# A change to a kernel

A Trainium2 kernel in raw Bass. Each change is traced through the code before it is run; then its result is given, and at the end why.

## The inputs

From the reference program:

~~~python
kernel_name = 'mk_pixart_seq_d1_seqx_r2_222b25'
~~~

The reference program's inputs, by name, type and shape:

~~~text
x: float32 [16, 256, 512]
cond_1024: float32 [16, 512]
ctx_1024: float32 [16, 256, 512]
L0_xcond_ln1_w: float32 [1024, 512]
L0_xcond_ln1_b: float32 [1024]
L0_xcond_ln2_w: float32 [1024, 512]
L0_xcond_ln2_b: float32 [1024]
L0_xcond_ln3_w: float32 [1024, 512]
L0_xcond_ln3_b: float32 [1024]
L0_xcond_qkv_w: float32 [1536, 512]
L0_xcond_sa_out_w: float32 [512, 512]
L0_xcond_q_w: float32 [512, 512]
L0_xcond_k_w: float32 [512, 512]
L0_xcond_v_w: float32 [512, 512]
L0_xcond_ca_out_w: float32 [512, 512]
L0_xcond_ffn_w1: float32 [2048, 512]
L0_xcond_ffn_b1: float32 [2048]
L0_xcond_ffn_w2: float32 [512, 2048]
L0_xcond_ffn_b2: float32 [512]
~~~

## The kernel

This version passes the check below. Parts that the changes do not touch are left out, as marked.

~~~python
from contextlib import ExitStack
import concourse.bass as bass
import numpy as np
from concourse import mybir
F32 = mybir.dt.float32
F32R = mybir.dt.float32r
ACT = mybir.ActivationFunctionType
ALU = mybir.AluOpType
AX = mybir.AxisListType
P = 128
EPS = 1e-5
ROPE_BASE = 10000.0
MATS = "qkvo"
KC = 4
T = 2
LAG = 8
def stage_order(B):
    N = 2 * B
    places = {}
    def put(place, *step):
        places.setdefault(place, []).append(step)
    def weight_rows(place, rows, gap):
        for n, row in enumerate(rows):
            if n < 4:
                put(place, "w_load", *row)
        for n, row in enumerate(rows):
            put(place + gap * (n + 1), "w_split", *row)
            if n + 4 < len(rows):
                put(place + gap * (n + 1), "w_load", *rows[n + 4])
    def layer_rows(layer, m):
        return [(layer, m, c) for c in range(KC)]
    def spread(first, count, units):
        last = {}
        for n, unit in enumerate(units):
            place = first + n * count // len(units)
            put(place, *unit)
            last[unit[:4]] = place
        return last
    def project(m, i, t):
        return [("project", m, i, t, c) for c in range(KC)]
    def turns(last):
        for step, place in last.items():
            put(place + 5, "rope_high", *step[1:])
            put(place + 7, "rope_low", *step[1:])
            put(place + 7, "spill", *step[1:])
    def shares(*stretches):
        last = {}
        for first, count, units in stretches:
            last.update(spread(first, count, units))
        return last
    for i in range(-1, N):
        p, ahead = 48 * i, i + 2
        if 0 <= i < 4:
            n, h = 1 + i // 2, i % 2
            for c in range(KC):
                put(p + 20 if i == 0 else p - 14, "mod_load", n, h, c)
            for k, kind in enumerate(("mod", "mod_copy", "mod_turn", "mod_add")):
                put(p + 30 + k, kind, n, h)
        if ahead < N + 2:
            put(p - 13, "stats", ahead, 0)
            put(p - 5, "stats", ahead, 1)
            put(p - 4, "norm", ahead)
            put(p + 1, "scale", ahead, 0)
            put(p + 5, "scale", ahead, 1)
            x_place = p + (31 if ahead == B else 16)
            for half in range(2):
                put(x_place + 3 * half, "turn_x", ahead, half)
                put(x_place + 2 + 3 * half, "x_high", ahead, half)
                put(x_place + 4 + 3 * half, "x_low", ahead, half)
        if ahead < N:
            if ahead >= B:
                put(p - 10, "ctx_load", ahead)
                put(p + 6, "ctx_split", ahead)
            k, q, v = (project(m, ahead, 0) + project(m, ahead, 1) for m in "kqv")
            if ahead < B:
                turns(shares((p + 29, 6, k[:4]), (p + 45, 7, k[4:])))
                spread(p + 66, 11, v)
            else:
                turns(spread(p + 18, 11, k))
                if ahead == B:
                    spread(p + 45, 7, v)
                else:
                    shares((p + 29, 6, v[:4]), (p + 45, 7, v[4:]))
            turns(spread(p + 52, 14, q))
        if i >= 1:
            put(p + 20, "res_load", i - 1)
            spread(p + 36, 9, [("project", "o", i - 1, t, c) for cs in (range(KC - 1), (KC - 1,)) for t in range(T) for c in cs])
            put(p + 47, "store", i - 1)
        if i == B - 2:
            weight_rows(p + 6, layer_rows(1, "k"), 2)
            weight_rows(p + 30, layer_rows(1, "v"), 2)
            weight_rows(p + 38, layer_rows(1, "q"), 2)
        if i == B:
            weight_rows(p + 45, layer_rows(1, "o"), 2)
        if i == N - 2:
            weight_rows(p - 14, [("ffn", k % (3 * KC), 0) for k in range(KC, 4 * KC)], 4)
    for G in range(2 * N):
        for half in range(2):
            put(24 * G + 12 * half + 10, "max_split", G, half)
            put(24 * G + 12 * half + 19, "max_turn", G, half)
            put(24 * G + 12 * half + 20, "max_copy", G, half)
        if G:
            put(24 * G - 20, "stack", "k", G)
            put(24 * G - 17, "stack", "q", G)
    for quad in range(4 * N):
        place = 3 * (4 * quad + LAG + 5) + 2
        for n, kind in enumerate(("mix", "invert", "divide", "o_split", "o_low")):
            put(place + 2 * n, kind, quad)
    rows = {m: layer_rows(0, m) for m in MATS}
    for c, row in enumerate(rows["o"]):
        put(4 * c + 4, "w_split", *row)
    yield ("pick",)
    for h in range(2):
        yield ("mod_load", 0, h, None)
    for row in rows["k"]:
        yield ("w_load", *row)
    for t in range(T):
        yield ("stats", 0, t)
    yield ("norm", 0)
    for t in range(T):
        yield ("scale", 0, t)
    for h in range(2):
        for kind in ("mod", "mod_copy", "mod_turn", "mod_add"):
            yield (kind, 0, h)
    for half in range(2):
        yield ("turn_x", 0, half)
    def split(m, cs, after=None):
        for c in cs:
            yield ("w_split", *rows[m][c])
            if after:
                yield ("w_load", *rows[after][c])
    def rotated(m, t):
        for kind in ("rope_high", "rope_low", "spill"):
            yield (kind, m, 0, t)
        if t == 0:
            yield ("stack", m, 0)
    yield ("x_high", 0, 0)
    yield ("x_low", 0, 0)
    yield from split("k", (0, 1), "q")
    yield ("x_high", 0, 1)
    yield ("x_low", 0, 1)
    yield from split("k", (2, 3), "q")
    early = [step for place in sorted(places) if place < -24 for step in places.pop(place)]
    turns_of_x = ("turn_x", "x_high", "x_low")
    yield from (step for step in early if step[0] not in turns_of_x)
    yield from project("k", 0, 0)
    yield from split("q", (0, 1), "v")
    yield from rotated("k", 0)
    yield from (step for step in early if step[0] in turns_of_x)
    yield from project("k", 0, 1)
    yield from split("q", (2, 3), "v")
    yield from rotated("k", 1)
    for t in range(T):
        yield from project("q", 0, t)
        yield from split("v", (2 * t, 2 * t + 1), "o")
        yield from rotated("q", t)
    yield ("b1_load",)
    for place in sorted(place for place in places if place < 0):
        yield from places.pop(place)
    for t in range(T):
        yield from project("v", 0, t)
    HEADS = 16 * N
    for n in range(HEADS + LAG + 6):
        for part in range(3):
            if part == 0 and n < HEADS:
                yield ("scores", n)
            if part == 1 and n >= LAG and n - LAG < HEADS:
                yield ("weigh", n - LAG)
            for step in places.pop(3 * n + part, ()):
                yield step
    assert not places, places
    yield ("res_load", N - 1)
    for t in range(T):
        yield from project("o", N - 1, t)
    yield ("store", N - 1)
def block_kernel(nc, x, condT, ctxT, lnT, lnb, attnT, w1T, b1, w2T, b2, cos, sin, pick, ident_in, x1, x2, out):
    B, L, D = x.shape
    H = 2 * pick.shape[1]
    HD = D // H
    HALF = HD // 2
    F = b1.shape[1] * P
    HG = H // 2
    FC = F // P
    ROWS = 3 * HD
    OH = 4
    MROWS = ROWS + 2 * OH
    N_ITEMS = 2 * B
    EARLY = 3 * KC
    order = list(stage_order(B))
    kinds = {}
    nth = {}
    for step in order:
        kinds[step[0]] = kinds.get(step[0], 0) + 1
        nth[step] = kinds[step[0]]
    products, raw_turn = {}, {}
    for step in order:
        if step[0] == "project" and step[4] == KC - 1:
            products[step[1:4]] = len(products) + 1
    ropes = {}
    for m, i, t in products:
        if m in "qk":
            ropes[m, i, t] = len(ropes) + 1
    values, sums = {}, {}
    for m, i, t in products:
        if m == "v":
            values[i, t] = len(values) + 1
        if m == "o":
            sums[i, t] = len(sums) + 1
    NW = 4
    slot_loads, turn = [0] * NW, 0
    for step in order:
        if step[0] == "w_load":
            slot = turn % NW
            turn += 1
        elif step[0] == "mod_load" and step[1]:
            slot = step[3]
        else:
            continue
        slot_loads[slot] += 1
        raw_turn[step] = (slot, slot_loads[slot])
    raw_before, held = {}, {}
    for step in order:
        if step in raw_turn:
            slot = raw_turn[step][0]
            raw_before[step] = held.get(slot)
            held[slot] = step
    bank_users = []
    for step in order:
        if step[0] == "turn_x":
            bank_users.append(step)
        elif (step[0] == "project" and step[4] == 0) or step[0] in ("mod", "mod_turn"):
            bank_users.append(step)
    bank_turn = {step: n for n, step in enumerate(bank_users)}
    NB = 3
    score_users = [step for step in order if step[0] in ("scores", "weigh", "max_turn")]
    score_turn = {step: n for n, step in enumerate(score_users)}
    NS = 4
    with ExitStack() as whole:
        turned = {m: nc.dram_tensor(f"{m}_turned", (2, D, 2, L), F32, kind="Internal").ap() for m in "qk"}
        def sem(name):
            return whole.enter_context(nc.semaphore(name))
        def keep(name, shape, dt=F32):
            return whole.enter_context(nc.sbuf_tensor(name, shape, dt))
        ident = keep("ident", [P, P])
        gb = keep("gb", [P, 3, 2 * KC, B])
        neg_half = keep("neg_half", [P, 4])
        w_hi, w_lo = (keep(f"w_{part}", [P, 4 * KC, D], F32R) for part in ("hi", "lo"))
        xx_hi, xx_lo = (keep(f"xx_{part}", [P, 2, KC, L], F32R) for part in ("hi", "lo"))
        res = keep("res", [P, T, D])
        b1_sb = keep("b1_sb", [P, F // P])
        x_out, b1_in = sem("x_out"), sem("b1_in")
        def hidden_row(k):
            c = k // 2
            if k % 2 == 0:
                return w1T[:, c * P:(c + 1) * P].rearrange("(k p) f -> p k f", p=P)
            return w2T[c * P:(c + 1) * P, :]
        def hidden_view(k, raw):
            return raw.rearrange("p (k f) -> p k f", k=KC) if k % 2 == 0 else raw
        w_split = sem("w_split")
        with ExitStack() as stage:
            def sb(name, shape, dt=F32):
                return stage.enter_context(nc.sbuf_tensor(name, shape, dt))
            w_raw = sb("w_raw", [P, NW, D])
            ln_b = sb("ln_b", [P, 3, 2 * KC])
            cond_sb = sb("cond_sb", [P, (KC + 1) * B])
            cos_sb = sb("cos_sb", [P, L])
            pick_sb = sb("pick_sb", [P, OH])
            sin_sb = sb("sin_sb", [P, 2, L])
            xn = sb("xn", [P, T, D])
            stats = sb("stats", [P, T, 6])
            mv = sb("mv", [P, T, 2])
            rstd_in = sb("rstd_in", [P, T])
            rstd = sb("rstd", [P, T])
            xT = sb("xT", [P, KC, L])
            (x_hi, ctx_hi), (x_lo, ctx_lo) = ([both[:, n, :, :] for n in range(2)] for both in (xx_hi, xx_lo))
            rope_c = [sb(f"rope_c{n}", [P, 2, L]) for n in range(2)]
            rope_s = sb("rope_s", [P, 2, L])
            NT = 2
            rot_hi, rot_lo = (sb(f"rot_{part}", [P, NT, 2, L], F32R) for part in ("hi", "lo"))
            NG = 3
            qT = sb("qT", [MROWS, NG, HG, L], F32R)
            kT = sb("kT", [MROWS, NG, HG, L], F32R)
            NV = 3
            v_sb = [sb(f"v_sb{n}", [P, T, D]) for n in range(NV)]
            neg_max = [sb(f"neg_max{n}", [P, T, HG]) for n in range(2)]
            max_parts = sb("max_parts", [P, T, MROWS])
            NP = 6
            prob = sb("prob", [P, NP, T, L])
            sums_sb = sb("sums_sb", [P, NP, L])
            ones = sb("ones", [P, HD])
            o_sb = sb("o_sb", [P, L])
            o_hi = sb("o_hi", [P, KC, L], F32R)
            o_lo = sb("o_lo", [P, KC, L], F32R)
            def psum(name, n):
                return stage.enter_context(nc.psum_tensor(name, [P, n, 512], F32))
            ps_s = psum("ps_s", NS)
# ... lines 297 to 308 left out
            STACKS = {"q": 2, "k": 3}
# ... lines 310 to 325 left out
            def by_halves(w, row, m):
                if m not in ("q", "k"):
                    return w[:, row, :]
                return w[:, row, :].rearrange("p (s h d) -> p h s d", s=2, d=HALF)
            def bank(step):
                return bank_turn[step] % NB
# ... lines 332 to 348 left out
            def score_bank(step):
                return score_turn[step] % NS
            def scores_left(step):
                n = score_turn[step] - NS
                if n < 0:
                    return None
                old = score_users[n]
                return {"scores": max_done, "weigh": exp_done, "max_turn": maxes_copied}[old[0]], nth[old]
            def sides(m, i):
                if m == "o":
                    return o_hi, o_lo
                if i < B and i % 2 == 0 or B <= i < N_ITEMS and m in "kv" or i == N_ITEMS + 1:
                    return ctx_hi, ctx_lo
                return x_hi, x_lo
            def x_users(i):
                before = i - 2 if i < B or i > N_ITEMS else i - 1
                readers = "qkv" if before < B else "q" if i <= N_ITEMS else "kv"
                return max(products[m, before, t] for m in readers for t in range(T))
            def raw_left(step):
                old = raw_before[step]
                if old is None:
                    return None
                if old[0] == "w_load":
                    return w_split, nth["w_split", *old[1:]]
                return mod_turned, nth["mod_turn", *old[1:3]]
            def x_ready(m, i, c):
                if m == "o":
                    return o_lo_done, KC * i + c + 1
                half = c // 2
                if m in "kv" and i >= B:
                    return ctx_low_done, 2 * (i - B) + half + 1
                return x_low_done, nth["x_low", i, half]
            def last_use(m, layer, c):
                return nth["project", m, layer * B + B - 1, 1, c]
            def rot_free(n):
                m, i, t = list(ropes)[n - 1 - NT]
                return spilled[m][t], 32 * (i + 1)
            def attention_tensor(eng):
                for step in order:
# ... lines 388 to 394 left out
                    if kind == "mod":
# ... lines 396 to 399 left out
                        for c in range(KC):
                            if n:
                                slot, loads = raw_turn["mod_load", n, h, c]
                                eng.wait_ge(raw_in[slot], 16 * loads)
                                row = w_raw[:, slot, :]
                            else:
                                eng.wait_ge(first_in[h][c // 2], 16)
                                row = first_mods[h][c]
# ... lines 408 to 427 left out
                    elif kind == "project":
# ... lines 429 to 435 left out
                        for j, (a, w) in enumerate(((hi, w_hi), (hi, w_lo), (lo, w_hi))):
# ... lines 437 to 440 left out
                            for s in range(2):
                                ins = eng.matmul(ps_g[:, b, s * L:(s + 1) * L], w[:, row, (T * s + t) * P:(T * s + t + 1) * P], a[:, c, :],
                                                 start=c == 0 and j == 0 and s == 0, stop=c == KC - 1 and j == 2, skip_group_check=True)
                        ins.then_inc(product_done if c == KC - 1 else rows_used, 1)
                    elif kind == "scores":
                        n = step[1]
# ... lines 447 to 494 left out
            def attention_scalar(eng):
# ... lines 496 to 502 left out
                for step in order:
                    kind = step[0]
                    if kind == "w_split":
                        layer, m, c = step[1:]
                        slot, loads = raw_turn["w_load", layer, m, c]
                        row = m if layer == "ffn" else MATS.index(m) * KC + c
                        eng.wait_ge(raw_in[slot], 16 * loads)
                        if layer == 1:
                            used = nth["project", m, B - 1, 1, c] - products[m, B - 1, 1]
                            if c == KC - 1:
                                eng.wait_ge(product_done, products[m, B - 1, 1])
                            else:
                                eng.wait_ge(rows_used, used + 1)
                        if layer == "ffn":
                            eng.wait_ge(product_done, products[MATS[m // KC], 2 * B - 1, 1])
                        eng.activation(by_halves(w_hi, row, m), w_raw[:, slot, :], ACT.Copy).then_inc(w_hi_done, 1)
# ... lines 519 to 524 left out
                    elif kind == "turn_x":
# ... lines 526 to 530 left out
                        if i and half == 0:
                            if i < B or i >= N_ITEMS:
                                eng.wait_ge(x_low_done, nth["x_low", i - 1, 1])
                            else:
                                eng.wait_ge(ctx_low_done, 2 * (i - B + 1))
                        eng.wait_ge(x_turned, nth[step])
                        for c in range(2):
                            k = 2 * half + c
                            ins = eng.activation(xT[:, k, :], ps_g[:, bank(step), c * L:(c + 1) * L], ACT.Identity,
                                                 bias=gb[:, layer, KC + k, b:b + 1], scale=gb[:, layer, k, b:b + 1])
                        ins.then_inc(x_full, 1)
                    elif kind == "x_high":
# ... lines 543 to 548 left out
                    elif kind == "ctx_split":
                        i = step[1]
                        eng.wait_ge(ctx_in, 16 * (i - B + 1))
                        before, readers = (i - 1, "kv") if i > B else (i - 2, "qkv")
                        eng.wait_ge(product_done, max(products[m, before, t] for m in readers for t in range(T)))
                        for half in range(2):
# ... lines 555 to 578 left out
                    elif kind == "weigh":
# ... lines 580 to 583 left out
                        eng.activation(prob[:, n % NP, :, :].rearrange("p t l -> p (t l)"), ps_s[:, score_bank(step), :], ACT.Exp,
                                       scale=HD ** -0.5).then_inc(exp_done, 1)
                    elif kind == "invert":
                        quad = step[1]
# ... lines 588 to 591 left out
                        eng.wait_ge(log_done, quad + 1)
                        eng.activation(o_sb[:, :], o_sb[:, :], ACT.Exp, scale=-1.0).then_inc(den_inverted, 1)
                    elif kind == "o_split":
                        quad = step[1]
# ... lines 596 to 600 left out
            def attention_vector(eng):
# ... lines 602 to 604 left out
                for step in order:
                    kind = step[0]
                    if kind == "stats":
                        i, t = step[1:]
                        eng.wait_ge(x_in, 16 * (i + 1))
                        if i:
                            eng.wait_ge(norm_means, T * i)
                        eng.bn_stats(stats[:, t, :], xn[:, t, :]).then_inc(norm_stats, 1)
                    elif kind == "norm":
                        i = step[1]
                        eng.wait_ge(norm_stats, T * (i + 1))
                        if i:
                            eng.wait_ge(x_normed, T * i)
                        for t in range(T):
                            eng.bn_aggr(mv[:, t, :], stats[:, t, :]).then_inc(norm_means, 1)
                        eng.wait_ge(norm_means, T * (i + 1))
                        if i:
                            eng.wait_ge(rstd_done, i)
                        eng.tensor_scalar(rstd_in[:, :], mv[:, :, 1], EPS, None, ALU.add).then_inc(norm_var, 1)
                    elif kind == "scale":
                        i, t = step[1:]
                        eng.wait_ge(rstd_done, i + 1)
                        eng.tensor_scalar(xn[:, t, :], xn[:, t, :], mv[:, t, 0:1], rstd[:, t:t + 1],
                                          ALU.subtract, ALU.mult).then_inc(x_normed, 1)
                    elif kind == "mod_add":
# ... lines 630 to 636 left out
                        for c in range(KC):
                            if c:
                                eng.wait_ge(mod_added, KC * (nth[step] - 1) + c)
                            ins = eng.tensor_tensor(mine, of_chunk[:, c, :, 0:B], mine if c else before, ALU.add)
                            ins.then_inc(mod_added, 1)
                        if h == 0:
                            eng.wait_ge(mod_added, KC * nth[step])
                            eng.tensor_scalar(mine, mine, 1.0, None, ALU.add).then_inc(gb_ready, 1)
                    elif kind == "w_split":
                        layer, m, c = step[1:]
                        slot = raw_turn["w_load", layer, m, c][0]
                        row = m if layer == "ffn" else MATS.index(m) * KC + c
                        eng.wait_ge(w_hi_done, nth[step])
                        eng.tensor_tensor(by_halves(w_lo, row, m), w_raw[:, slot, :], by_halves(w_hi, row, m).bitcast(F32),
# ... lines 651 to 710 left out
            def attention_gpsimd(eng):
                eng.memset(ones[:, :], 1.0).then_inc(ones_set, 1)
                eng.wait_ge(constants_set, 1)
                for step in order:
                    kind = step[0]
                    if kind == "norm":
                        i = step[1]
                        eng.wait_ge(norm_var, i + 1)
# ... lines 719 to 751 left out
            def attention_sync(eng):
                def load_x(i):
                    layer, b = divmod(i, B)
                    if i:
                        eng.wait_ge(x_turned, nth["turn_x", i - 1, 1])
                    if layer:
                        eng.wait_ge(x_out, 16 * (i - B + 1))
                    eng.dma_start(xn[:, :, :], (x, x1, x2)[layer][b].rearrange("(t p) d -> p t d", p=P)).then_inc(x_in, 16)
                load_x(0)
                eng.dma_start(cond_sb[:, 0:KC * B].rearrange("p (c b) -> p c b", b=B), condT.rearrange("(c p) b -> p c b", p=P)).then_inc(small_in["cond"], 16)
                for step in order:
# ... lines 763 to 765 left out
                    elif kind == "mod_load":
                        n, h, c = step[1:]
                        source = lnT[n, :, h * D:(h + 1) * D].rearrange("(c p) d -> p c d", p=P)
                        if n == 0:
                            for part in range(2):
                                row = prob_row[:, 2 * (2 * h + part) * D:2 * (2 * h + part + 1) * D] if 2 * h + part < 3 else sums_row[:, 0:2 * D]
                                eng.dma_start(row.rearrange("p (c d) -> p c d", d=D), source[:, 2 * part:2 * part + 2, :]).then_inc(first_in[h][part], 16)
                            continue
# ... lines 774 to 777 left out
                    elif kind == "w_load":
                        layer, m, c = step[1:]
                        slot = raw_turn[step][0]
                        if left := raw_left(step):
                            eng.wait_ge(*left)
                        if layer == "ffn":
                            eng.dma_start(hidden_view(m, w_raw[:, slot, :]), hidden_row(m)).then_inc(raw_in[slot], 16)
                        else:
                            eng.dma_start(w_raw[:, slot, :],
                                          attnT[layer, MATS.index(m), c * P:(c + 1) * P, :]).then_inc(raw_in[slot], 16)
# ... lines 788 to 803 left out
                    elif kind == "stack":
# ... lines 805 to 810 left out
                        if m == "q":
                            eng.dma_start(qT[0:2 * HD, G % NG, :, :].bitcast(F32),
                                          heads.rearrange("(h d) s l -> (d s) h l", d=HD)).then_inc(stack_in[m][g], 16)
                            eng.dma_start(qT[2 * HD:ROWS, G % NG, :, :].bitcast(F32),
                                          heads[:, 0].rearrange("(h d) l -> d h l", d=HD)).then_inc(stack_in[m][g], 16)
                        else:
                            for s in range(2):
                                eng.dma_start(kT[s:2 * HD:2, G % NG, :, :].bitcast(F32),
# ... lines 819 to 821 left out
                    elif kind == "res_load":
                        i = step[1]
                        layer, b = divmod(i, B)
                        if i:
                            eng.wait_ge(x_out, 16 * i)
                        eng.dma_start(res[:, :, :], (x1 if layer else x)[b].rearrange("(t p) d -> p t d", p=P)).then_inc(res_in, 16)
                    elif kind == "store":
                        i = step[1]
                        layer, b = divmod(i, B)
                        eng.wait_ge(res_added, sums[i, 1])
                        eng.dma_start((x2 if layer else x1)[b].rearrange("(t p) d -> p t d", p=P), res[:, :, :]).then_inc(x_out, 16)
            with nc.Block() as block:
                block.tensor(attention_tensor)
# ... lines 835 to 838 left out
        with ExitStack() as stage:
            def sb(name, shape, dt=F32):
                return stage.enter_context(nc.sbuf_tensor(name, shape, dt))
            U = 4 * P
            UT = U // P
            NU = B * L // U
            PER = U // L
            more_hi, more_lo = (sb(f"f_w_{part}", [P, 2 * FC - 4 * KC, D], F32R) for part in ("hi", "lo"))
            NR = 4
# ... lines 848 to 850 left out
            f_res = sb("f_res", [P, UT, D])
            stats = sb("f_stats", [P, UT, 6])
            mv = sb("f_mv", [P, UT, 2])
            rstd_in = sb("f_rstd_in", [P, UT])
# ... lines 855 to 859 left out
            NH = 2
# ... lines 861 to 863 left out
            ps_y = stage.enter_context(nc.psum_tensor("ps_y", [P, UT, 512], F32))
            ps_h = stage.enter_context(nc.psum_tensor("ps_h", [P, 2, 512], F32))
            ps_x = stage.enter_context(nc.psum_tensor("ps_x", [P, 2, 512], F32))
# ... lines 867 to 876 left out
            def rows_of(which, c):
                k = 2 * c + which - 1
                if k < 4 * KC:
                    return w_hi[:, k, :], w_lo[:, k, :]
                return more_hi[:, k - 4 * KC, :], more_lo[:, k - 4 * KC, :]
            def hidden_order():
                ahead = EARLY
                for n in range(NU * FC + 1):
                    u, c = divmod(n, FC)
                    if u < NU:
                        yield ("up", u, c)
                        if u == 0:
                            while ahead < min(EARLY + 2 * c + 2, 2 * FC):
                                yield ("split", ahead)
                                ahead += 1
                        if u + 1 < NU:
                            if c == FC - KC - 4:
                                yield ("norm", u + 1)
                            if FC - KC - 1 <= c < FC - 1:
                                yield ("turn", u + 1, c - (FC - KC - 1))
# ... lines 897 to 899 left out
            def down_before(a):
                return a - NH + 1
# ... lines 902 to 945 left out
            def downs(a):
                u, c = divmod(a, FC)
                if c == FC - 1:
                    return y_done, UT * (u + 1)
                return down_done, a + 1 - u
            def hidden_scalar(eng):
                for step in hidden:
# ... lines 953 to 957 left out
                    elif step[0] == "turn":
# ... lines 959 to 963 left out
                        for j in range(PER):
                            b = u * PER + j
                            eng.activation(xT[:, j * L:(j + 1) * L], ps_x[:, n % 2, j * L:(j + 1) * L], ACT.Identity,
                                           bias=gb[:, 2, KC + k, b:b + 1], scale=gb[:, 2, k, b:b + 1]).then_inc(fx_full, 1)
                        eng.wait_ge(fx_full, PER * (n + 1))
                        if u >= 2 and k == 0:
# ... lines 970 to 984 left out
            def hidden_vector(eng):
                eng.memset(half_sb[:, :], -0.5).then_inc(half_set, 1)
                for step in hidden:
                    if step[0] == "norm":
                        u = step[1]
                        for j in range(PER):
                            eng.wait_ge(fx_in[j], 16 * u)
                        for t in range(UT):
                            eng.bn_stats(stats[:, t, :], xn[:, t, :]).then_inc(f_stats, 1)
                        eng.wait_ge(f_stats, UT * u)
                        if u > 1:
                            eng.wait_ge(fx_normed, u - 1)
                        for t in range(UT):
                            eng.bn_aggr(mv[:, t, :], stats[:, t, :]).then_inc(f_means, 1)
                        eng.wait_ge(f_means, UT * u)
                        if u > 1:
# ... lines 1001 to 1029 left out
            def hidden_gpsimd(eng):
                def residual(u):
                    for j in range(PER):
                        eng.wait_ge(fres_in[j], 16 * (u + 1))
                    for t in range(UT):
                        eng.tensor_tensor(f_res[:, t, :], f_res[:, t, :], b2_sb[:, :], ALU.add).then_inc(b2_added, 1)
# ... lines 1036 to 1038 left out
                for step in hidden:
                    if step[0] == "norm":
                        u = step[1]
                        eng.wait_ge(f_var, u)
# ... lines 1043 to 1048 left out
                def load(u, dst, loaded):
                    if u == NU - 1:
                        eng.wait_ge(x_out, 16 * N_ITEMS)
                    for j in range(PER):
                        eng.dma_start(dst[:, j * T:(j + 1) * T, :],
                                      x2[u * PER + j].rearrange("(t p) d -> p t d", p=P)).then_inc(loaded[j], 16)
                def load_row(k):
                    n = k - EARLY
                    eng.dma_start(hidden_view(k, raw[n % NR][:, :]), hidden_row(k)).then_inc(fraw_in[n % NR], 16)
# ... lines 1058 to 1085 left out
def rope_tables(length, half):
    inv_freq = (1.0 / np.float32(ROPE_BASE) ** (np.arange(half, dtype=np.float32) / np.float32(half))).astype(np.float32)
    ang = np.arange(length, dtype=np.float32)[None, :] * np.tile(inv_freq, P // half)[:, None]
    cos = np.cos(ang).astype(np.float32)
    sin = np.sin(ang).astype(np.float32)
    return cos, np.stack([-sin, sin], 1)
def kernel(x, cond_1024, ctx_1024, L0_xcond_ln1_w, L0_xcond_ln1_b, L0_xcond_ln2_w, L0_xcond_ln2_b,
# ... lines 1093 to 1097 left out
    B, L, D = a["x"].shape
# ... lines 1099 to 1105 left out
    arrays = {
# ... lines 1107 to 1118 left out
        "pick": np.tile(np.eye(D // (2 * half) // 2, dtype=np.float32), (2, 1)),
# ... lines 1120 to 1123 left out
    ins = [nc.dram_tensor(f"in_{n}", v.shape, mybir.dt.from_np(v.dtype), kind="ExternalInput").ap() for n, v in arrays.items()]
    x1, x2 = (nc.dram_tensor(n, (B, L, D), F32, kind="Internal").ap() for n in ("x_after_self", "x_after_cross"))
    out = nc.dram_tensor("out_y", (B, L, D), F32, kind="ExternalOutput").ap()
# ... lines 1127 to 1130 left out
~~~

## The check

Each version is built for the chip and then run in the instruction-level simulator with its race detector on. The run must end, and the outputs must be finite and agree with the reference within bounds. A version can fail by a data race, a semaphore race, a deadlock, NaN or inf, wrong values, a read of memory that it has not written, or a refusal by the build. The simulator fills memory that was never written with NaN and refuses most reads of bytes that still belong to an earlier tile.

## Change 1, to the kernel above

~~~diff
--- before.py
+++ after.py
@@ -57,12 +57,13 @@
             for k, kind in enumerate(("mod", "mod_copy", "mod_turn", "mod_add")):
                 put(p + 30 + k, kind, n, h)
         if ahead < N + 2:
-            put(p - 13, "stats", ahead, 0)
-            put(p - 5, "stats", ahead, 1)
-            put(p - 4, "norm", ahead)
-            put(p + 1, "scale", ahead, 0)
-            put(p + 5, "scale", ahead, 1)
-            x_place = p + (31 if ahead == B else 16)
+            late = {N: 52, N + 1: 28}.get(ahead, 0)
+            put(p + late - 13, "stats", ahead, 0)
+            put(p + late - 5, "stats", ahead, 1)
+            put(p + late - 4, "norm", ahead)
+            put(p + late + 1, "scale", ahead, 0)
+            put(p + late + 5, "scale", ahead, 1)
+            x_place = p + late + (31 if ahead == B else 16)
             for half in range(2):
                 put(x_place + 3 * half, "turn_x", ahead, half)
                 put(x_place + 2 + 3 * half, "x_high", ahead, half)
@@ -75,13 +76,18 @@
             if ahead < B:
                 turns(shares((p + 29, 6, k[:4]), (p + 45, 7, k[4:])))
                 spread(p + 66, 11, v)
+            elif ahead == N - 1:
+                turns(shares((p + 18, 8, k[:4]), (p + 50, 10, k[4:])))
+                turns(shares((p + 27, 9, q[:4]), (p + 66, 12, q[4:])))
+                shares((p + 96, 12, v[:4]), (p + 112, 12, v[4:]))
             else:
                 turns(spread(p + 18, 11, k))
                 if ahead == B:
                     spread(p + 45, 7, v)
                 else:
                     shares((p + 29, 6, v[:4]), (p + 45, 7, v[4:]))
-            turns(spread(p + 52, 14, q))
+            if ahead != N - 1:
+                turns(spread(p + 52, 14, q))
         if i >= 1:
             put(p + 20, "res_load", i - 1)
             spread(p + 36, 9, [("project", "o", i - 1, t, c) for cs in (range(KC - 1), (KC - 1,)) for t in range(T) for c in cs])
@@ -93,7 +99,9 @@
         if i == B:
             weight_rows(p + 45, layer_rows(1, "o"), 2)
         if i == N - 2:
-            weight_rows(p - 14, [("ffn", k % (3 * KC), 0) for k in range(KC, 4 * KC)], 4)
+            weight_rows(p + 10, [("ffn", k % (3 * KC), 0) for k in range(KC, 2 * KC)], 4)
+            weight_rows(p + 34, [("ffn", k, 0) for k in range(KC)], 4)
+            weight_rows(p + 76, [("ffn", k, 0) for k in range(2 * KC, 3 * KC)], 4)
     for G in range(2 * N):
         for half in range(2):
             put(24 * G + 12 * half + 10, "max_split", G, half)
~~~

### Trace

1. The diff, hunk by hunk.
 - Hunk 1: `late` moves `stats`, `norm`, `scale`, `turn_x`, `x_high` and `x_low` by 52 places for item N and by 28 for item N+1. Touched: `xn`, `stats`, `mv`, `rstd`, `xT`, `xx_hi/lo`, `ps_g` banks, `x_in`, `x_turned`.
 - Hunk 2: the k, q and v projections of item N-1 are spread differently. Touched: `ps_g`, `product_done`, the rope slots, the `turned` DRAM tensors.
 - Hunk 3: the ffn weight rows go in three batches. Touched: `w_raw` slots, `w_hi/w_lo` rows, `raw_in`.

2. Common origin: let z = 48(N-3), the p of `ahead == N-1`. Then p = z+48 for `ahead == N` and p = z+96 for `ahead == N+1`.
 - k: t=0 at z+18, 20, 22, 24; t=1 at z+50, 52, 55, 57.
 - q: t=0 at z+27, 29, 31, 33; t=1 at z+66, 69, 72, 75.
 - v: t=0 at z+96, 99, 102, 105; t=1 at z+112, 115, 118, 121.
 - Item N: `stats` z+87 and z+95, `norm` z+96, `scale` z+101 and z+105, `turn_x` z+116 and z+119, `x_high` z+118 and z+121, `x_low` z+120 and z+123.
 - Item N+1: `stats` z+111 and z+119, `norm` z+120, `scale` z+125 and z+129, `turn_x` z+140 and z+143, `x_high` z+142 and z+145.

3. Do the spills of item N-1 precede its stacks? `turns` puts a spill 7 places after the last step: k0 z+31, q0 z+40, k1 z+64, q1 z+82. The prologue's `rotated` yields `stack` right after t = 0, and `w[:, row, (T * s + t) * P:...]` makes t a group of output columns, so group G = 2i+t needs only its own t. Group 2N-2 stacks at z+76 (k) and z+79 (q), after z+31 and z+40. Group 2N-1 stacks at z+100 and z+103, after z+64 and z+82. The q1 spill at z+82 would be late only for group 2N-2, which does not read it. In order.

4. Are the x buffers overwritten too early? For item N, `x_users` gives before = N-1 and readers "q": last product at z+75, first `x_high` at z+118. For item N+1 it gives readers "kv" of N-1: last product z+121, first `x_high` z+142. `sides` sends N to `x_hi` and N+1 to `ctx_hi`. The awaited products come earlier in the order, so neither clobbering nor a forward wait arises.

5. Do the ffn splits overwrite live weights? Rows 4..7 load at z+58 and split at z+62 to z+74; the scalar wait is `products[MATS[m // KC], 2 * B - 1, 1]`, k, finished at z+57. Rows 0..3 load at z+82 and split at z+86 to z+98, after q at z+75. Rows 8..11 load at z+124 and split at z+128 to z+140, after v at z+121. Each batch's `raw_left` names a split of an earlier batch. All twelve rows below `EARLY = 3 * KC` are still covered. This closes.

6. Is `xn` handed over in an order that can proceed? There is one `xn`. The load of the next item has
 `if i: eng.wait_ge(x_turned, nth["turn_x", i - 1, 1])`,
 and the vector step has `eng.wait_ge(x_in, 16 * (i + 1))`. So `stats(N+1, 0)` on VectorE cannot pass until `turn_x(N, 1)` has been completed.
 Before the change, for an ordinary item, `turn_x` half 1 stood at p+19 and the next item's first `stats` at p+48-13 = p+35 (for `ahead == B`, p+34 against p+35). The turn always came first. Now `stats(N+1, 0)` is at z+111 and `turn_x(N, 1)` at z+119: VectorE waits for something eight places ahead of it. A forward wait is harmless only if the engine being waited for can get there without VectorE.

7. What must be done between z+111 and z+119? z is a multiple of 48, so scores fall at z+111, 114, 117 and weighs at z+112, 115, 118. `max_turn` falls at 24G+12·half+19; with G = 2N-2 and half 0 that is z+115, yielded after that place's `weigh`. The score bank users run:
 scores 111, weigh 112, scores 114, weigh 115, max_turn 115, scores 117, weigh 118.
 `scores_left` makes each user wait for the user four turns earlier (`NS = 4`):
 - scores 117 waits for weigh 112: `exp_done`, ScalarE.
 - weigh 118 waits for scores 114: `max_done`, at the count of scores 114.

8. Can `max_done` for scores 114 be reached while VectorE is held? The line incrementing it is left out. The data are in `ps_s`, and the result is a maximum along the free dimension into `neg_max`/`max_parts`. GpSimd cannot read PSUM, as the Trainium skill's PSUM page states, and the skill's GPSIMD page assigns free-dimension reductions to VectorE. ScalarE's activation has only an adding accumulator. So this increment belongs to VectorE, whose program follows `for step in order`. Scores 111 is yielded before the place's steps, so its maximum precedes the stalled `stats`; scores 114 comes after it. VectorE runs its queue in order and cannot skip the wait.

9. Does the circle close? VectorE at `stats(N+1, 0)` waits for `x_in` = 16(N+2). The sync load waits for `x_turned` of `turn_x(N, 1)`. TensorE reaches that step at z+119 only after weigh 118. Weigh 118 waits for `max_done` of scores 114. VectorE produces that only after `stats(N+1, 0)`. Every link is a count that no other step supplies. More banks in `ps_g` do not help, because the stall is in `ps_s`. DMA speed cannot help either, since the load is never issued.

10. Could the tensor program issue `turn_x(N, 1)` earlier than its place? The body is left out, but the visible head is `for step in order`, and `bank_turn` and `nth` count in that same order. The scalar evacuation likewise waits for `nth[step]`. Nothing printed hoists it.

11. Forecast: the projections, ffn rows and operand buffers look orderly. The new placement of item N+1's first `stats`, ahead of item N's last `turn_x`, should make a cycle of VectorE, sync and TensorE near the end of attention, on every schedule. One unseen link is which engine increments `max_done`, and there the hardware rules leave VectorE. A hang is expected before any output can be compared.

Verdict before the run: it deadlocks (chance of passing: 5 in 100).

### Result

The version deadlocked.

~~~text
DeadlockException: Deadlock detected!
simulate(): machine quiescent with 9 timeline(s) still parked — deadlock:
  Core 0: PE waits for DVE, DVE waits for SP, SP waits for PE.
  Core 0: PE is stuck at I-12973 (Matmult, kernel.py:480): max_done (Sem164) is 502 and must be >= 503. DVE I-21115 (TensorReduce, kernel.py:702) would add 1, but comes 2 instructions after I-21112, where DVE is stuck; 9 more instructions would add to it.
  Core 0: DVE is stuck at I-21112 (EventSemaphore, just before kernel.py:620): x_in (Sem113) is 528 and must be >= 544. SP I-25224 (DMACopy, kernel.py:767) would add 16, but comes 1 instruction after I-25223, where SP is stuck.
  Core 0: SP is stuck at I-25223 (EventSemaphore, just before kernel.py:767): x_turned (Sem130) is 65 and must be >= 66. PE I-12985 (Matmult, kernel.py:433) would add 1, but comes 10 instructions after I-12973, where PE is stuck; 2 more instructions would add to it.
  Core 0: PL is stuck at I-23596 (EventSemaphore, just before kernel.py:758): exp_done (Sem145) is 495 and must be >= 496. ACT I-17171 (Activation, kernel.py:592) would add 1, but comes 1 instruction after I-17170, where ACT is stuck; 16 more instructions would add to it.
  Core 0: ACT is stuck at I-17170 (EventSemaphore, just before kernel.py:592): weigh_done (Sem134) is 495 and must be >= 496. PE I-12974 (Matmult, kernel.py:480) would add 1, but comes 1 instruction after I-12973, where PE is stuck; 16 more instructions would add to it.
~~~

## Trying a fix

Steps 6 to 9 found this. `max_done` 502 short of 503 is scores 502 at z+114, awaited by weigh 495 at z+118; `x_in` 528 short of 544 is item N+1 = 33; `x_turned` 65 short of 66 is its missing `turn_x(N, 1)`. The repair must place `stats` after z+119.

~~~diff
--- before.py
+++ after.py
@@ -58,5 +58,5 @@
                 put(p + 30 + k, kind, n, h)
         if ahead < N + 2:
-            late = {N: 52, N + 1: 28}.get(ahead, 0)
+            late = {N: 52, N + 1: 44}.get(ahead, 0)
             put(p + late - 13, "stats", ahead, 0)
             put(p + late - 5, "stats", ahead, 1)
~~~

Item N+1's first `stats` moves to z+127, after `turn_x(N, 1)` at z+119 and `x_low(N, 1)` at z+123, so VectorE no longer holds back the maxima TensorE needs. Its own turns move to z+156 and z+159, its last `x_low` to z+163, inside the loop's last place z+185. Banks then follow the `o` products ending at z+139. The risk is a hidden wait in a left-out line, or a race in code the hang never reached. Chance of passing: 88 in 100.

The patched version passed the check.

The pass confirms that the wait cycle is gone; the patched version was not run on a chip. The patch cures the order and keeps the change's other moves, but puts item N+1 16 places later, where 8 would already put its `stats` behind `turn_x(N, 1)`, at the same place but later in the order. "The repair must place `stats` after z+119" is too strong: it is enough that `turn_x(N, 1)` comes first in the order, so moving it earlier is another place to mend, and by step 6 even a forward wait is harmless if the turn can be reached without VectorE. No run tested each hunk alone.

## Why change 1 failed

The rule comes from the code's waits on the one `xn`: the last `turn_x` of an item must come before the next item's first `stats`, unless the turn can be reached without anything that VectorE does after that `stats`. For ordinary items the 48-place spacing left 16 places between the two steps, and item B's later turn still left one. Change 1 made `late` 24 smaller for item N+1 than for item N, more than those 16, and here the turn did need VectorE's later maximum.

A chip would likely hang too (not run): the Trainium skill's PSUM page gives VectorE a strict FIFO and says matmuls start and complete in program order.

The trace in hindsight. The forecast was right, and by the real cause. Steps 6 to 9 decided it, and they hold. Step 8 inferred the engine behind `max_done` from engine limits because the incrementing line is left out; the message's DVE TensorReduce I-21115 confirms it. Step 10 took the left-out tensor body to follow `order`; the message agrees, placing the `x_turned` matmul I-12985 ten instructions after the stuck I-12973. The trace named no second fault, and the patched version showed none.

To carry over. When steps of a shared schedule are delayed by different amounts, check that the step releasing a single buffer still comes before the next item's first in-order wait for its reload. If it does not, follow that engine's other increments, here `max_done` through the four score banks.
